# A change to a kernel

A Trainium2 kernel in raw Bass. Each change is traced through the code before it is run; then its result is given, and at the end why.

## The inputs

From the reference program:

~~~python
kernel_name = 'mk_vit_tower_d1_tok_img1024_r4_1e751f'
~~~

The reference program's inputs, by name, type and shape:

~~~text
x: float32 [2, 1, 1024, 256]
L0_tok_W1: float32 [256, 128]
L0_tok_b1: float32 [128]
L0_tok_W2: float32 [128, 1]
L0_tok_b2: float32 [1]
L0_attn_W_kv: float32 [256, 64]
L0_attn_g_kv: float32 [64]
L0_attn_W_kdec: float32 [64, 256]
L0_attn_W_vdec: float32 [64, 256]
L0_attn_W_q: float32 [256, 128]
L0_attn_W_qdec: float32 [128, 256]
L0_attn_W_krope: float32 [256, 512]
L0_attn_W_qrope: float32 [128, 512]
L0_attn_W_o: float32 [256, 256]
L0_ffn_gate_weight: float32 [8, 256]
L0_ffn_gate_up_proj: float32 [8, 512, 256]
L0_ffn_down_proj: float32 [8, 256, 256]
L0_ffn_similarity_matrix: float32 [8, 8]
~~~

## The kernel

This version passes the check below. Parts that the changes do not touch are left out, as marked.

~~~python
from contextlib import ExitStack
import concourse.bass as bass
from concourse import mybir
F32 = mybir.dt.float32
F32R = mybir.dt.float32r
ALU = mybir.AluOpType
ACT = mybir.ActivationFunctionType
AX = mybir.AxisListType
P = 128
B, T, D = 2, 1024, 256
TT = B * T // P
BT = T // P
DC = D // P
HEADS, CON, ROPE = 16, 16, 32
HD = CON + ROPE
J = 4
G = HEADS // J
KVR, QR = 64, 128
E, F = 8, 256
FC = F // P
TOKH = 128
W = 512
# ... lines 23 to 25 left out
class Chain:
    def __init__(self, eng, sem, base=0):
        self.eng, self.sem, self.base, self.n = eng, sem, base, 0
    def did(self, ins):
        self.n += 1
        ins.then_inc(self.sem, 1)
        return ins
    def settle(self):
        self.eng.wait_ge(self.sem, self.base + self.n)
# ... lines 35 to 37 left out
def three(pe, out, stat, mov, first=True, last=True):
    (sh, sl), (mh, ml) = stat, mov
    pe.matmul(out, sh, mh, start=first, stop=False)
    pe.matmul(out, sh, ml, start=False, stop=False)
    return pe.matmul(out, sl, mh, start=False, stop=last)
def prepare(nc, d, k):
    with ExitStack() as ctx:
        def sb(name, shape, dt=F32):
            return ctx.enter_context(nc.sbuf_tensor(name, shape, dt))
        def sem(name):
            return ctx.enter_context(nc.semaphore(name))
# ... lines 49 to 90 left out
        hid_ps, hid_ready, en_ps = sem("hid_ps"), sem("hid_ready"), sem("en_ps")
        diff_ready, exp_ready, var_ready, sd_ready = (sem(n) for n in ("diff_ready", "exp_ready", "var_ready", "sd_ready"))
        xn_ready, turned, hi_ready, lo_ready = (sem(n) for n in ("xn_ready", "turned", "hi_ready", "lo_ready"))
        low_split, const_ready, kv_ps, kv_sq, kv_mean, kv_sd = (sem(n) for n in (
            "low_split", "const_ready", "kv_ps", "kv_sq", "kv_mean", "kv_sd"))
        qc_ps, qc_hi, qc_lo = sem("qc_ps"), sem("qc_hi"), sem("qc_lo")
        kvn_ready, kv_turned, kv_hi, kv_split = sem("kvn_ready"), sem("kv_turned"), sem("kv_hi"), sem("kv_split")
        dve_step, pool_step, mask_in = sem("dve_step"), sem("pool_step"), sem("mask_in")
        with nc.Block() as block:
            @block.sync
            def _(sp):
# ... lines 102 to 106 left out
                sp.dma_start(b2[:], d["b2"].rearrange("(p a) -> p a", a=1).to_broadcast([P, 1])).then_inc(tok_w_in, 16)
# ... lines 108 to 110 left out
                sp.dma_start(gkv[:], d["g_kv"].rearrange("(a r) -> a r", a=1).to_broadcast([P, KVR])).then_inc(low_w_in, 16)
                sp.dma_start(wkr[:], d["W_krope"].rearrange("(c p) n -> p c n", p=P)).then_inc(dec_w_in, 16)
                sp.dma_start(wqx[:, :, 0:J * ROPE], d["W_qrope"].rearrange("p (g n) -> p g n", g=G)).then_inc(dec_w_in, 16)
                sp.dma_start(wqx[:, :, J * ROPE:J * HD], d["W_qdec"].rearrange("p (g n) -> p g n", g=G)).then_inc(dec_w_in, 16)
                for r in range(2):
                    rows = slice(r * KVR, (r + 1) * KVR)
                    sp.dma_start(wkx[rows, :, 0:J * CON], d["W_kdec"].rearrange("p (g n) -> p g n", g=G)).then_inc(dec_w_in, 16)
                    sp.dma_start(wkx[rows, :, J * CON:], d["W_vdec"].rearrange("p (g n) -> p g n", g=G)).then_inc(dec_w_in, 16)
                sp.dma_start(k["cos"][:], d["cos"].rearrange("(t p) r -> p t r", p=P)).then_inc(tab_in, 16)
                sp.dma_start(k["sin"][:], d["sin"].rearrange("(t p) r -> p t r", p=P)).then_inc(tab_in, 16)
                sp.wait_ge(tab_in, 32)
            @block.gpsimd
            def _(pool):
# ... lines 124 to 136 left out
                step.settle()
                pool.tensor_copy(k["ident_r"][:], k["ident"][:])
                pool.tensor_copy(k["mask_qk"][:], mask1[:])
                pool.tensor_copy(k["mask_kq"][:], mask2[:]).then_inc(const_ready, 1)
                pool.wait_ge(low_w_in, 48)
                step.did(pool.tensor_copy(wqh[:], wq[:]))
                step.did(pool.tensor_copy(wkvh[:], wkv[:]))
                step.settle()
                pool.tensor_tensor(wql[:], wq[:], wqh[:].bitcast(F32), ALU.subtract)
                pool.tensor_tensor(wkvl[:], wkv[:], wkvh[:].bitcast(F32), ALU.subtract).then_inc(low_split, 1)
                pool.wait_ge(dec_w_in, 16 * 7)
                for raw, name in ((wkr, "wkr"), (wqx, "wqx"), (wkx, "wkx")):
                    step.did(pool.tensor_copy(k[name + "h"][:], raw[:]))
                step.settle()
                for raw, name in ((wkr, "wkr"), (wqx, "wqx"), (wkx, "wkx")):
# ... lines 152 to 158 stand in the diff
                for i in range(4):
                    t = 4 * n + i
                    last = pe.matmul(ps[2][:, t:t + 1], hid[:, n % 2, i * P:(i + 1) * P], w2[:], start=True, stop=True)
                last.then_inc(en_ps, 1)
            @block.tensor
            def _(pe):
                pe.wait_ge(xT_in, 32)
                pe.wait_ge(tok_w_in, 64)
                for n in range(NW):
                    if n >= 2:
                        pe.wait_ge(hid_ready, n - 1)
                    for c in range(DC):
                        last = pe.matmul(ps[n % 2][:], w1[:, c, :], xT[:, c, n * W:(n + 1) * W],
# ... lines 172 to 177 left out
                for n in range(NW):
                    pe.wait_ge(xn_ready, 4 * n + 4)
                    for c in range(DC):
# ... lines 181 to 186 left out
                        last.then_inc(turned, 1)
                pe.wait_ge(low_split, 1)
                for n in range(NW):
                    pe.wait_ge(lo_ready, DC * n + 2)
                    cols = slice(n * W, (n + 1) * W)
                    for t in range(4 * n, 4 * n + 4):
                        tok = slice(t * P, (t + 1) * P)
# ... lines 194 to 212 left out
            def _(act):
# ... lines 214 to 220 left out
                act.activation(ex[:], de[:], ACT.Exp).then_inc(exp_ready, 1)
# ... lines 222 to 243 left out
            def _(dve):
# ... lines 245 to 251 left out
                dve.tensor_tensor(de[:], en[:], en[:], ALU.subtract).then_inc(diff_ready, 1)
# ... lines 253 to 267 left out
                dve.tensor_scalar(ve[:], mv[:, :, 1], 1e-5, None, ALU.add).then_inc(var_ready, 1)
# ... lines 269 to 271 left out
                for t in range(TT):
                    dve.tensor_scalar(xn[:, t, :], k["h"][:, t, :], mv[:, t, 0:1], rstd[:, t:t + 1],
                                      ALU.subtract, ALU.mult).then_inc(xn_ready, 1)
                for n in range(NW):
                    for c in range(DC):
                        m = n * DC + c
                        dve.wait_ge(hi_ready, m + 1)
                        dve.tensor_tensor(k["xl"][:, c, n * W:(n + 1) * W], ps[4 + m % 4][:],
                                          k["xh"][:, c, n * W:(n + 1) * W].bitcast(F32), ALU.subtract).then_inc(lo_ready, 1)
                for n in range(NW):
                    dve.wait_ge(qc_hi, n + 1)
                    dve.tensor_tensor(k["ql"][:, n * W:(n + 1) * W], ps[n % 2][:],
                                      k["qh"][:, n * W:(n + 1) * W].bitcast(F32), ALU.subtract).then_inc(qc_lo, 1)
# ... lines 285 to 287 left out
                dve.tensor_scalar(kvm[:], kvr[:], 1.0 / KVR, 1e-6, ALU.mult, ALU.add).then_inc(kv_mean, 1)
# ... lines 289 to 295 left out
                step.settle()
                for r in range(2):
                    last = dve.tensor_tensor(kvd[:, :, r * KVR:(r + 1) * KVR], kvn[:],
                                             gkv[:].rearrange("p (a r) -> p a r", a=1).to_broadcast([P, TT, KVR]), ALU.mult)
                last.then_inc(kvn_ready, 1)
                dve.wait_ge(const_ready, 1)
                for n in range(NW):
                    dve.wait_ge(kv_hi, n + 1)
                    dve.scalar_tensor_tensor(out=kvtmp(k, n), in0=kvhi[:, n % 2, :].bitcast(F32), scalar=lowrow[:, 0:1],
                                             in1=ps[4 + n][:], op0=ALU.mult, op1=ALU.add).then_inc(kv_split, 1)
def kvtmp(k, n):
    return k["kv"][:, n * W:(n + 1) * W]
def chunks():
    for t in range(BT):
        for ck in range(t // 4 + 1):
            yield t, ck, min(W, (t + 1) * P - ck * W)
def steps():
    for c in range(BT // 4):
        for kt in range(4 * c + 4):
# ... lines 315 to 322 stand in the diff
            return ctx.enter_context(nc.sbuf_tensor(name, shape, dt))
# ... lines 324 to 340 stand in the diff
        prep = [ctx.enter_context(nc.psum_tensor(f"prep{i}", [P, W], F32)) for i in range(2)]
        mxp = [ctx.enter_context(nc.psum_tensor(f"mxp{i}", [P, W], F32)) for i in range(2)]
        sc = [ctx.enter_context(nc.psum_tensor(f"sc{i}", [P, W], F32)) for i in range(2)]
# ... lines 344 to 572 stand in the diff
            return ctx.enter_context(nc.sbuf_tensor(name, shape, dt))
        def sem(name):
            return ctx.enter_context(nc.semaphore(name))
        att, h, ident = k["att"], k["h"], k["ident"]
        wo = sb("wo", [P, DC, D])
        attT = sb("attT", [P, DC, B * T])
        stats = sb("stats2", [P, TT, 6])
        mv = sb("mv2", [P, TT, 2])
        ve = sb("ve2", [P, TT])
        sd = sb("sd2", [P, TT])
        rstd = sb("rstd2", [P, TT])
        xn = att
        yT = attT
        yh = k["xh"]
        yl = k["xl"]
# ... lines 588 to 599 left out
        S = {n: sb("s_" + n, [P, TT]) for n in ("mx", "sum", "r", "m1", "m2", "c", "w1", "w2", "t")}
        rank = sb("rank", [P, E])
        M = {n: sb("m_" + n, [P, E, E]) for n in ("sim", "ms", "eq", "cd", "map", "id", "t")}
        V = {n: sb("v_" + n, [P, E]) for n in ("pres", "prim", "neg", "bs", "c", "go", "stay")}
# ... lines 604 to 607 left out
        (wo_in, gw_in, at_turned, at_ready, o_ps, h_ready, var_ready, sd_ready, xn_ready, y_turned, y_full, y_hi, y_lo,
         lg_ps, lg_max, ex_ready, pres_ready, pres_ps, cb_ready, w_split, gu_ps, sg_ready, hm_ready,
         hmh_ready, hml_ready, w_hi, dn_ps, acc_done, dve_step, pool_step, out_done, const2) = (sem(n) for n in (
# ... lines 611 to 614 left out
        ex_in = [sem(f"ex_in{u}") for u in range(2)]
        with nc.Block() as block:
            @block.sync
            def _(sp):
                sp.dma_start(wo[:], d["W_o"].rearrange("(c p) n -> p c n", p=P)).then_inc(wo_in, 16)
                sp.dma_start(gw[:], d["gateT"].rearrange("(c p) e -> p c e", p=P)).then_inc(gw_in, 16)
                sp.dma_start(M["sim"][:].rearrange("p a b -> p (a b)"),
                             d["sim"].rearrange("a b -> (a b)").rearrange("(o n) -> o n", o=1).to_broadcast([P, E * E])).then_inc(gw_in, 16)
                with sp.Fori(0, E // 2) as e2:
                    for u in range(2):
                        e = e2 * 2 + u
                        sp.wait_ge(w_split, 1 + e2 * 2 if u == 0 else e2 * 2)
                        sp.dma_start(gu[:, u], d["guT"][bass.ds(e, 1)].rearrange("o (c p) f -> p (o c) f", p=P)).then_inc(ex_in[u], 16)
                        sp.dma_start(dn[:, u], d["dnT"][bass.ds(e, 1)].rearrange("o (c p) f -> p (o c) f", p=P)).then_inc(ex_in[u], 16)
# ... lines 629 to 632 left out
            def _(pool):
                pool.iota(iot[:], pattern=[[-1, E]], base=E, channel_multiplier=0,
                          allow_small_or_imprecise_dtypes=True).then_inc(pool_step, 1)
# ... lines 636 to 648 left out
            def _(pe):
# ... lines 650 to 685 left out
                def up(e2, u, n):
                    it = e2 * (2 * NW) + u * NW + n
                    cols = slice(n * W, (n + 1) * W)
# ... lines 689 to 697 left out
                def down(e2, u, n):
# ... lines 699 to 701 left out
                    for i in range(4):
                        pe.wait_ge(acc_done, 1 + it)
                        tok = slice(i * P, (i + 1) * P)
# ... lines 705 to 715 left out
            def _(act):
# ... lines 717 to 729 left out
                for n in range(NW):
                    for c in range(DC):
                        m = n * DC + c
                        cols = slice(n * W, (n + 1) * W)
# ... lines 734 to 752 left out
            def _(dve):
                step = Chain(dve, dve_step)
                def did(ins):
                    step.did(ins)
                    step.settle()
# ... lines 758 to 774 left out
                for n in range(NW):
                    for c in range(DC):
                        m = n * DC + c
                        cols = slice(n * W, (n + 1) * W)
# ... lines 779 to 786 left out
                did(dve.tensor_reduce(S["mx"][:], lg, AX.X, ALU.max))
# ... lines 788 to 801 left out
                dve.tensor_reduce(V["pres"][:], R["f1"][:].rearrange("p t e -> p e t"), AX.X, ALU.add).then_inc(pres_ready, 1)
# ... lines 803 to 835 left out
                dve.tensor_reduce(R["cb"][:], prod[:], AX.X, ALU.add).then_inc(cb_ready, 1)
                dve.wait_ge(cb_ready, 1)
                head_start(dve, hm_ready, acc_done)
                with dve.Fori(0, E // 2) as e2:
                    for u in range(2):
                        for n in range(NW):
                            it = e2 * (2 * NW) + u * NW + n
                            r = n % 2
                            for fc in range(FC):
                                dve.wait_ge(sg_ready, it * FC + fc + 1)
                                dve.tensor_tensor(hm[:, r, fc, :], sg[:, r, fc, :], ps[2 * fc + 1][:], ALU.mult).then_inc(hm_ready, 1)
                            for fc in range(FC):
                                dve.wait_ge(hmh_ready, it * FC + fc + 1)
                                dve.tensor_tensor(hml[:, r, fc, :], hm[:, r, fc, :], hmh[:, r, fc, :].bitcast(F32), ALU.subtract).then_inc(hml_ready, 1)
                            for i in range(4):
                                t = 4 * n + i
                                dve.wait_ge(dn_ps, 1 + it * 4 + i + 1)
                                last = dve.scalar_tensor_tensor(out=h[:, t, :], in0=ps[4 + i][:, 0:D],
                                                                scalar=R["cb"][:, t, bass.ds(e2 * 2 + u, 1)], in1=h[:, t, :],
                                                                op0=ALU.mult, op1=ALU.add)
                            last.then_inc(acc_done, 1)
def tower(nc, d):
    with ExitStack() as ctx:
        def sb(name, shape, dt=F32):
            return ctx.enter_context(nc.sbuf_tensor(name, shape, dt))
        k = {
            "h": sb("h", [P, TT, D]),
            "cos": sb("cos", [P, BT, ROPE]), "sin": sb("sin", [P, BT, ROPE]),
# ... lines 864 to 870 stand in the diff
                return inner.enter_context(nc.sbuf_tensor(name, shape, dt))
            att = sb("att", [P, TT, D])
            k.update({
                "qh": sbi("qh", [P, B * T], F32R), "ql": sbi("ql", [P, B * T], F32R), "kv": sbi("kv", [P, B * T], F32R),
# ... lines 875 to 888 stand in the diff
            'L0_attn_W_vdec', 'L0_attn_W_q', 'L0_attn_W_qdec', 'L0_attn_W_krope', 'L0_attn_W_qrope', 'L0_attn_W_o']
def kernel(**inputs):
    import numpy as np
    import concourse.bacc as bacc
    from concourse.bass_utils import run_bass_kernel_spmd
    nc = bacc.Bacc("TRN2", target_bir_lowering=False, num_devices=1, dynamic_dma_scratch_size=1024)
    nc.disable_value_cache = True
    x = np.asarray(inputs["x"])
    tokens = x.reshape(B * T, D)
    arrays = {n.split("_", 2)[2]: np.ascontiguousarray(inputs[n]) for n in _WEIGHTS}
    arrays["x"] = np.ascontiguousarray(tokens)
    arrays["xT"] = np.ascontiguousarray(tokens.T)
    arrays["gateT"] = np.ascontiguousarray(np.asarray(inputs["L0_ffn_gate_weight"]).T)
# ... lines 902 to 904 left out
    inv_freq = 1.0 / 10000.0 ** (np.arange(0, ROPE, 2, dtype=np.float32) / ROPE)
    freqs = np.outer(np.arange(T, dtype=np.float32), inv_freq)
    arrays["cos"] = np.cos(np.concatenate([freqs, freqs], -1)).astype(np.float32)
# ... lines 908 to 914 left out
~~~

## The check

Each version is built for the chip and then run in the instruction-level simulator with its race detector on. The run must end, and the outputs must be finite and agree with the reference within bounds. A version can fail by a data race, a semaphore race, a deadlock, NaN or inf, wrong values, a read of memory that it has not written, or a refusal by the build. The simulator fills memory that was never written with NaN and refuses most reads of bytes that still belong to an earlier tile. The race detector takes semaphore waits and drains, with what follows from them, as order. Queue order serves between TensorE's matmuls and transposes, except in the row-tile case below; on another engine it does not order a compute instruction's write after an earlier compute instruction's read, whatever the distance. It also counts as data races, when nothing orders them, two engines on one PSUM bank and 32-partition quadrant, reads included; two matmuls from different row tiles of one tiling mode into one bank and quadrant; and two Pool instructions in which different Q7 cores both read or both write the same 16 partitions, the cores being counted from each operand's start partition. A wait on an engine's compute instruction covers its earlier compute instructions. Most reads of SBUF or PSUM bytes last written under another tensor's name are refused, padding included.

## Change 1, to the kernel above

~~~diff
--- before.py
+++ after.py
@@ -152,7 +152,7 @@
                     pool.tensor_tensor(k[name + "l"][:], raw[:], k[name + "h"][:].bitcast(F32), ALU.subtract)
                 step.did(pool.memset(k["vst"][:], 0.0))
                 step.settle()
-                step.did(pool.memset(k["vst"][:, :, :, CON:CON + 1], 1.0))
+                step.did(pool.memset(k["vst"][:, :, :, :, CON:CON + 1], 1.0))
                 step.settle()
             def energies(pe, n):
                 pe.wait_ge(hid_ready, n + 1)
@@ -315,8 +315,38 @@
             yield c, kt, max(0, kt - 4 * c) * P
 CH = list(chunks())
 ST = list(steps())
-NCH, NST = J * len(CH), len(ST)
-NSU = J * NST
+NC, NS = len(CH), len(ST)
+RAWS = 4
+PROBS = 4
+TILES = ((0, 3), (3, 6), (6, 8), (8, 8))
+def slot(tiles):
+    first_x, x = 2, 0
+    share = {7: 2, 8: 2}
+    where = dict(zip((2, 5, 8), range(*tiles)))
+    for u in range(NS):
+        yield "S", u
+        if u < 2:
+            yield "T", u
+        if u in where:
+            yield "P", where[u]
+        if u >= first_x:
+            for _ in range(share.get(u, 1)):
+                yield "X", x
+                x += 1
+        if u:
+            yield "V", u - 1
+    yield "V", NS - 1
+    yield "M", 0
+    yield "O", 0
+def slots(g, last):
+    for b in range(B):
+        half = g * 2 + b
+        final = last and b == B - 1
+        for j in range(J):
+            more = not (final and j == J - 1)
+            tiles = (0, 0) if final else TILES[j]
+            ev = [e for e in slot(tiles) if more or e[0] not in "TXM"]
+            yield half * J + j, half, j, b, ev
 def attention(nc, k):
     with ExitStack() as ctx:
         def sb(name, shape, dt=F32):
@@ -324,17 +354,17 @@
         def sem(name):
             return ctx.enter_context(nc.semaphore(name))
         SCALE = float(1.0 / (float(HD) ** 0.5))
-        raw = sb("raw", [P, 2, 7 * J * CON])
+        raw = sb("raw", [P, RAWS, 7 * J * CON])
         roc = sb("roc", [P, 2, 2 * J, ROPE])
         ros = sb("ros", [P, 2, 2 * J, ROPE])
         kraw = sb("kraw", [P, 2, J, HD])
-        qd = sb("qd", [P, BT, J, 2, HD])
-        khl = sb("khl", [P, BT, J, 2, HD], F32R)
-        prob = sb("prob", [P, 8, W])
-        mx = sb("mx", [P, J, BT])
-        mcol = sb("mcol", [P, J, BT, 2], F32R)
-        osb = sb("osb", [P, W])
-        rcp = sb("rcp", [P, 4, J])
+        qd = sb("qd", [P, 2, BT, J, 2, HD])
+        khl = sb("khl", [P, 2, BT, J, 2, HD], F32R)
+        prob = sb("prob", [P, PROBS, W])
+        mx = sb("mx", [P, 2, BT])
+        mcol = sb("mcol", [P, 2, BT, 2], F32R)
+        osb = sb("osb", [P, 2 * P])
+        rcp = sb("rcp", [P, BT])
         kst, qa, qb = k["kst"], k["qa"], k["qb"]
         xh, xl, qh, ql, kv, vst, att = (k[n] for n in ("xh", "xl", "qh", "ql", "kv", "vst", "att"))
         ident, ident_r, mask_qk, mask_kq = (k[n] for n in ("ident", "ident_r", "mask_qk", "mask_kq"))
@@ -344,229 +374,265 @@
         acc = ctx.enter_context(nc.psum_tensor("acc", [P, W], F32))
         otr = ctx.enter_context(nc.psum_tensor("otr", [P, W], F32))
         (proj_done, raw_ready, arr_ready, k_turned, q_turned, kst_ready, qa_ready, qb_ready, max_ps, max_taken,
-         mcol_ready, m_turned, mrow_ready, score_ps, exp_done, av_done, scores_done, o_taken, o_turned, att_ready,
-         pool_step, dve_step) = (sem(n) for n in (
+         mcol_ready, m_turned, mrow_ready, score_ps, exp_done, av_done, o_taken, o_turned, att_ready,
+         pool_step, dve_step, o_step) = (sem(n) for n in (
              "proj_done", "raw_ready", "arr_ready", "k_turned", "q_turned", "kst_ready", "qa_ready", "qb_ready",
              "max_ps", "max_taken", "mcol_ready", "m_turned", "mrow_ready", "score_ps", "exp_done", "av_done",
-             "scores_done", "o_taken", "o_turned", "att_ready", "at_pool_step", "at_dve_step"))
+             "o_taken", "o_turned", "att_ready", "at_pool_step", "at_dve_step", "o_step"))
+        def next_half(g, b):
+            return (g, 1) if b == 0 else (g + 1, 0)
         with nc.Block() as block:
             @block.tensor
             def _(pe):
-                def project(g, b, half):
-                    for t in range(BT):
-                        if t == 0:
-                            pe.wait_ge(kst_ready, 1 + 8 * half)
-                        elif t == 1:
-                            pe.wait_ge(qb_ready, 1 + 8 * half)
-                        else:
-                            pe.wait_ge(raw_ready, BT * half + t - 1)
-                        out = prep[t % 2]
-                        tok = slice((b * BT + t) * P, (b * BT + t + 1) * P)
-                        cols = bass.ds(g * J * ROPE, J * ROPE)
-                        for c in range(DC):
-                            three(pe, out[:, 0:J * ROPE], (xh[:, c, tok], xl[:, c, tok]),
-                                  (k["wkrh"][:, c, cols], k["wkrl"][:, c, cols]), c == 0, c == DC - 1)
-                        three(pe, out[:, J * ROPE:J * (ROPE + HD)], (qh[:, tok], ql[:, tok]),
-                              (k["wqxh"][:, bass.ds(g, 1), :], k["wqxl"][:, bass.ds(g, 1), :]))
-                        o = out[:, J * (ROPE + HD):7 * J * CON]
-                        pe.matmul(o, kv[:, tok], k["wkxh"][:, bass.ds(g, 1), :], start=True, stop=False)
-                        pe.matmul(o, kv[:, tok], k["wkxl"][:, bass.ds(g, 1), :], start=False, stop=True).then_inc(proj_done, 1)
-                def turn(half):
-                    pe.wait_ge(raw_ready, BT * half + BT)
-                    for m in range(2 * J):
-                        j, hh = m // 2, m % 2
-                        if j == 0:
-                            pe.wait_ge(arr_ready, 1 + BT * half + 4 * hh + 4)
-                        if m:
-                            pe.wait_ge(kst_ready, 1 + 8 * half + m)
+                def project(g, b, n, t, turned):
+                    if t >= 2:
+                        pe.wait_ge(raw_ready, n * BT + (t - 1))
+                    if turned is not None:
+                        pe.wait_ge(kst_ready, 1 + turned)
+                        pe.wait_ge(qb_ready, 1 + turned)
+                    out = prep[t % 2]
+                    tok = slice((b * BT + t) * P, (b * BT + t + 1) * P)
+                    cols = bass.ds(g * J * ROPE, J * ROPE)
+                    for c in range(DC):
+                        three(pe, out[:, 0:J * ROPE], (xh[:, c, tok], xl[:, c, tok]),
+                              (k["wkrh"][:, c, cols], k["wkrl"][:, c, cols]), c == 0, c == DC - 1)
+                    three(pe, out[:, J * ROPE:J * (ROPE + HD)], (qh[:, tok], ql[:, tok]),
+                          (k["wqxh"][:, bass.ds(g, 1), :], k["wqxl"][:, bass.ds(g, 1), :]))
+                    o = out[:, J * (ROPE + HD):7 * J * CON]
+                    pe.matmul(o, kv[:, tok], k["wkxh"][:, bass.ds(g, 1), :], start=True, stop=False)
+                    pe.matmul(o, kv[:, tok], k["wkxl"][:, bass.ds(g, 1), :], start=False, stop=True).then_inc(proj_done, 1)
+                def turn(hd, j, b, hh, projected):
+                    pe.wait_ge(raw_ready, projected)
+                    pe.wait_ge(kst_ready, 1 + hd * 2 + hh)
+                    for i in range(4):
+                        last = pe.transpose(prep[0][0:2 * HD, i * P:(i + 1) * P],
+                                            khl[:, b, 4 * hh + i, j].rearrange("p a r -> p (a r)").bitcast(F32), ident[:])
+                    last.then_inc(k_turned, 1)
+                    pe.wait_ge(qb_ready, 1 + hd * 2 + hh)
+                    for i in range(4):
+                        last = pe.transpose(prep[1][0:2 * HD, i * P:(i + 1) * P],
+                                            qd[:, b, 4 * hh + i, j].rearrange("p a r -> p (a r)"), ident[:])
+                    last.then_inc(q_turned, 1)
+                def maximum(hd, r, x):
+                    t, ck, w = CH[x]
+                    pe.wait_ge(kst_ready, 1 + hd * 2 + (1 + t // 4))
+                    pe.wait_ge(qb_ready, 1 + hd * 2 + (1 + t // 4))
+                    if x < 2:
+                        pe.wait_ge(mrow_ready, 1 + hd * 2)
+                    else:
+                        pe.wait_ge(max_taken, 1 + hd * NC + (x - 1))
+                    out = mxp[x % 2]
+                    q = slice(t * P, (t + 1) * P)
+                    diagonal = ck == t // 4
+                    keys = kst[0:2 * HD, r, ck * W:ck * W + w]
+                    pe.matmul(out[:, 0:w], qa[0:2 * HD, r, q], keys, start=True, stop=False)
+                    last = pe.matmul(out[:, 0:w], qb[0:2 * HD, r, q], keys, start=False, stop=not diagonal)
+                    if diagonal:
+                        last = pe.matmul(out[:, w - P:w], ident_r[:], mask_qk[:], start=False, stop=True)
+                    last.then_inc(max_ps, 1)
+                def turn_maxima(hd, r):
+                    pe.wait_ge(mcol_ready, hd + 1)
+                    for hh in range(2):
                         for i in range(4):
-                            last = pe.transpose(prep[0][0:2 * HD, i * P:(i + 1) * P],
-                                                khl[:, 4 * hh + i, j].rearrange("p a r -> p (a r)").bitcast(F32), ident[:])
-                        last.then_inc(k_turned, 1)
-                        if m:
-                            pe.wait_ge(qb_ready, 1 + 8 * half + m)
-                        for i in range(4):
-                            last = pe.transpose(prep[1][0:2 * HD, i * P:(i + 1) * P],
-                                                qd[:, 4 * hh + i, j].rearrange("p a r -> p (a r)"), ident[:])
-                        last.then_inc(q_turned, 1)
-                def maxima(half):
-                    for j in range(J):
-                        pe.wait_ge(kst_ready, 1 + 8 * half + 2 * j + 2)
-                        pe.wait_ge(qb_ready, 1 + 8 * half + 2 * j + 2)
-                        for i, (t, ck, w) in enumerate(CH):
-                            x = len(CH) * j + i
-                            pe.wait_ge(max_taken, 1 + NCH * half + max(x - 1, 0))
-                            out = mxp[x % 2]
-                            q = slice(t * P, (t + 1) * P)
-                            diagonal = ck == t // 4
-                            keys = kst[0:2 * HD, j, ck * W:ck * W + w]
-                            pe.matmul(out[:, 0:w], qa[0:2 * HD, j, q], keys, start=True, stop=False)
-                            last = pe.matmul(out[:, 0:w], qb[0:2 * HD, j, q], keys, start=False, stop=not diagonal)
-                            if diagonal:
-                                last = pe.matmul(out[:, w - P:w], ident_r[:], mask_qk[:], start=False, stop=True)
-                            last.then_inc(max_ps, 1)
-                def turn_maxima(half):
-                    pe.wait_ge(mcol_ready, half + 1)
-                    for m in range(2 * J):
-                        j, hh = m // 2, m % 2
-                        pe.wait_ge(mrow_ready, 1 + 8 * half + max(m - 1, 0))
-                        for i in range(4):
-                            last = pe.transpose(mxp[m % 2][0:2, i * P:(i + 1) * P],
-                                                mcol[:, j, 4 * hh + i, :].bitcast(F32), ident[:])
+                            last = pe.transpose(mxp[hh][0:2, i * P:(i + 1) * P],
+                                                mcol[:, r, 4 * hh + i, :].bitcast(F32), ident[:])
                         last.then_inc(m_turned, 1)
-                def score(half, s):
-                    c, kt, lo = ST[s]
-                    for j in range(J):
-                        x = J * s + j
-                        if kt == 0:
-                            pe.wait_ge(mrow_ready, 1 + 8 * half + 2 * j + c + 1)
-                        pe.wait_ge(exp_done, 1 + NSU * half + max(x - 1, 0))
-                        q = slice(c * W + lo, (c + 1) * W)
-                        key = slice(kt * P, (kt + 1) * P)
-                        out = sc[x % 2]
-                        diagonal = kt >= 4 * c
-                        pe.matmul(out[:, lo:W], kst[:, j, key], qa[:, j, q], start=True, stop=False)
-                        last = pe.matmul(out[:, lo:W], kst[0:2 * HD, j, key], qb[0:2 * HD, j, q], start=False, stop=not diagonal)
-                        if diagonal:
-                            last = pe.matmul(out[:, lo:lo + P], ident_r[:], mask_kq[:], start=False, stop=True)
-                        last.then_inc(score_ps, 1)
-                def values(half, s):
-                    c, kt, lo = ST[s]
-                    pe.wait_ge(exp_done, 1 + NSU * half + J * (s + 1))
+                def score(hd, r, u):
+                    c, kt, lo = ST[u]
                     if kt == 0:
-                        pe.wait_ge(o_taken, 1 + 2 * half + c)
-                    for j in range(J):
-                        last = pe.matmul(acc[32 * j:32 * j + 32, lo:W], vst[:, kt, j, :], prob[:, (J * s + j) % 8, lo:W],
-                                         start=(kt == 0), stop=(kt == 4 * c + 3))
+                        pe.wait_ge(mrow_ready, 1 + hd * 2 + (c + 1))
+                    pe.wait_ge(exp_done, 1 + hd * NS + (u - 1) if u else 1 + hd * NS)
+                    q = slice(c * W + lo, (c + 1) * W)
+                    key = slice(kt * P, (kt + 1) * P)
+                    out = sc[u % 2]
+                    diagonal = kt >= 4 * c
+                    pe.matmul(out[:, lo:W], kst[:, r, key], qa[:, r, q], start=True, stop=False)
+                    last = pe.matmul(out[:, lo:W], kst[0:2 * HD, r, key], qb[0:2 * HD, r, q], start=False, stop=not diagonal)
+                    if diagonal:
+                        last = pe.matmul(out[:, lo:lo + P], ident_r[:], mask_kq[:], start=False, stop=True)
+                    last.then_inc(score_ps, 1)
+                def values(hd, j, b, u):
+                    c, kt, lo = ST[u]
+                    pe.wait_ge(exp_done, 1 + hd * NS + (u + 1))
+                    if u == 0:
+                        pe.wait_ge(o_taken, 1 + hd)
+                    for i in range(lo // P, 4):
+                        last = pe.matmul(acc[32 * i:32 * i + 32, c * P:(c + 1) * P], vst[:, b, kt, j, :],
+                                         prob[:, u % PROBS, i * P:(i + 1) * P], start=(kt == 0), stop=(kt == 4 * c + i))
                     last.then_inc(av_done, 1)
-                def turn_outputs(half, c):
-                    pe.wait_ge(o_taken, 1 + 2 * half + c + 1)
-                    pe.wait_ge(att_ready, 1 + 2 * half + c)
-                    for i in range(4):
-                        last = pe.transpose(otr[:, i * P:(i + 1) * P], osb[:, i * P:(i + 1) * P], ident[:])
+                def turn_output(hd):
+                    pe.wait_ge(o_taken, 1 + hd + 1)
+                    pe.wait_ge(att_ready, 1 + hd)
+                    for c in range(2):
+                        last = pe.transpose(otr[:, c * P:(c + 1) * P], osb[:, c * P:(c + 1) * P], ident[:])
                     last.then_inc(o_turned, 1)
+                def group(g, last):
+                    for hd, half, j, b, events in slots(g, last):
+                        ng, nb = next_half(g, b)
+                        nj, tb = (j + 1, b) if j < J - 1 else (0, nb)
+                        for what, i in events:
+                            if what == "S":
+                                score(hd, j % 2, i)
+                            elif what == "V":
+                                values(hd, j, b, i)
+                            elif what == "T":
+                                if j == J - 1 and i == 0:
+                                    pe.wait_ge(arr_ready, 1 + half * BT + 2 * BT)
+                                turn(hd + 1, nj, tb, i, half * BT + (BT + TILES[j][0]))
+                            elif what == "X":
+                                maximum(hd + 1, nj % 2, i)
+                            elif what == "M":
+                                turn_maxima(hd + 1, nj % 2)
+                            elif what == "P":
+                                project(ng, nb, half + 1, i, hd * 2 + 4)
+                            else:
+                                turn_output(hd)
                 head_start(pe, k_turned, q_turned, av_done, o_turned)
-                with pe.Fori(0, G) as g:
-                    for b in range(B):
-                        half = g * 2 + b
-                        project(g, b, half)
-                        turn(half)
-                        maxima(half)
-                        turn_maxima(half)
-                        for s in range(NST):
-                            score(half, s)
-                            if s:
-                                values(half, s - 1)
-                            if s == 5:
-                                turn_outputs(half, 0)
-                        values(half, NST - 1)
-                        turn_outputs(half, 1)
+                for t in range(BT):
+                    project(0, 0, 0, t, None)
+                pe.wait_ge(arr_ready, 1 + BT)
+                for hh in range(2):
+                    turn(0, 0, 0, hh, BT)
+                for x in range(NC):
+                    maximum(0, 0, x)
+                turn_maxima(0, 0)
+                with pe.Fori(0, G - 1) as g:
+                    group(g, False)
+                group(G - 1, True)
             @block.scalar
             def _(act):
-                def raws(half):
-                    for t in range(BT):
-                        act.wait_ge(proj_done, BT * half + t + 1)
-                        act.wait_ge(arr_ready, 1 + BT * half + max(t - 1, 0))
-                        act.activation(raw[:, t % 2, :], prep[t % 2][:, 0:7 * J * CON], ACT.Copy).then_inc(raw_ready, 1)
-                def operands(half):
-                    act.wait_ge(av_done, 1 + NST * half)
-                    for m in range(2 * J):
-                        j, hh = m // 2, m % 2
-                        cols = slice(hh * W, (hh + 1) * W)
-                        act.wait_ge(k_turned, 1 + 8 * half + m + 1)
-                        act.activation(kst[0:2 * HD, j, cols], prep[0][0:2 * HD, :], ACT.Copy).then_inc(kst_ready, 1)
-                        act.wait_ge(q_turned, 1 + 8 * half + m + 1)
-                        act.activation(qa[0:2 * HD, j, cols], prep[1][0:2 * HD, :], ACT.Copy).then_inc(qa_ready, 1)
-                def exps(half):
-                    for s, (c, kt, lo) in enumerate(ST):
-                        act.wait_ge(av_done, 1 + NST * half + max(s - 1, 0))
-                        for j in range(J):
-                            x = J * s + j
-                            act.wait_ge(score_ps, NSU * half + x + 1)
-                            act.activation(prob[:, x % 8, lo:W], sc[x % 2][:, lo:W], ACT.Exp, scale=SCALE).then_inc(exp_done, 1)
+                def take_raw(n, t):
+                    act.wait_ge(proj_done, n * BT + (t + 1))
+                    if not (isinstance(n, int) and n * BT + t < RAWS):
+                        act.wait_ge(arr_ready, 1 + n * BT + (t + 1 - RAWS))
+                    act.activation(raw[:, t % RAWS, :], prep[t % 2][:, 0:7 * J * CON], ACT.Copy).then_inc(raw_ready, 1)
+                def operands(hd, r, hh):
+                    cols = slice(hh * W, (hh + 1) * W)
+                    act.wait_ge(k_turned, 1 + hd * 2 + (hh + 1))
+                    if not (isinstance(hd, int) and hd < 2):
+                        act.wait_ge(av_done, 1 + hd * NS - NS)
+                    act.activation(kst[0:2 * HD, r, cols], prep[0][0:2 * HD, :], ACT.Copy).then_inc(kst_ready, 1)
+                    act.wait_ge(q_turned, 1 + hd * 2 + (hh + 1))
+                    act.activation(qa[0:2 * HD, r, cols], prep[1][0:2 * HD, :], ACT.Copy).then_inc(qa_ready, 1)
+                def exponential(hd, u):
+                    lo = ST[u][2]
+                    act.wait_ge(score_ps, hd * NS + (u + 1))
+                    if not (isinstance(hd, int) and hd * NS + u < PROBS):
+                        act.wait_ge(av_done, 1 + hd * NS + (max(0, u + 1 - PROBS)))
+                    act.activation(prob[:, u % PROBS, lo:W], sc[u % 2][:, lo:W], ACT.Exp, scale=SCALE).then_inc(exp_done, 1)
+                def group(g, last):
+                    for hd, half, j, b, events in slots(g, last):
+                        for what, i in events:
+                            if what == "S":
+                                exponential(hd, i)
+                            elif what == "T":
+                                operands(hd + 1, (j + 1) % 2, i)
+                            elif what == "P":
+                                take_raw(half + 1, i)
                 head_start(act, kst_ready, exp_done)
-                with act.Fori(0, G) as g:
-                    for b in range(B):
-                        half = g * 2 + b
-                        raws(half)
-                        operands(half)
-                        exps(half)
+                for t in range(BT):
+                    take_raw(0, t)
+                for hh in range(2):
+                    operands(0, 0, hh)
+                with act.Fori(0, G - 1) as g:
+                    group(g, False)
+                group(G - 1, True)
             @block.gpsimd
             def _(pool):
-                PSTEP = 2 * BT
+                def arrange(n, b):
+                    PSTEP = 2 * BT
+                    if not (isinstance(n, int) and n < 2):
+                        pool.wait_ge(k_turned, 1 + n * (2 * J) - 2 * J)
+                        pool.wait_ge(q_turned, 1 + n * (2 * J) - 2 * J)
+                        pool.wait_ge(av_done, 1 + n * (NS * J) - NS * J)
+                    for t in range(BT):
+                        u, w = t % 2, t % RAWS
+                        pool.wait_ge(raw_ready, n * BT + (t + 1))
+                        rope = raw[:, w, 0:2 * J * ROPE].rearrange("p (h r) -> p h r", r=ROPE)
+                        cos = k["cos"][:, t:t + 1, :].to_broadcast([P, 2 * J, ROPE])
+                        pool.tensor_tensor(roc[:, u], rope, cos, ALU.mult)
+                        for lo, hi in ((0, ROPE // 2), (ROPE // 2, 0)):
+                            sin = k["sin"][:, t:t + 1, lo:lo + ROPE // 2].to_broadcast([P, 2 * J, ROPE // 2])
+                            pool.tensor_tensor(ros[:, u, :, lo:lo + ROPE // 2], rope[:, :, hi:hi + ROPE // 2], sin, ALU.mult)
+                        q0, k0, v0 = 2 * J * ROPE, 2 * J * ROPE + J * CON, 2 * J * ROPE + 2 * J * CON
+                        for r in range(2):
+                            pool.tensor_copy(qd[:, b, t, :, r, 0:CON], raw[:, w, q0:k0].rearrange("p (h r) -> p h r", r=CON))
+                        keys = raw[:, w, k0:v0].rearrange("p (h r) -> p h r", r=CON)
+                        pool.tensor_copy(kraw[:, u, :, 0:CON], keys)
+                        pool.tensor_copy(khl[:, b, t, :, 0, 0:CON], keys)
+                        pool.tensor_copy(vst[:, b, t, :, 0:CON],
+                                         raw[:, w, v0:].rearrange("p (h r) -> p h r", r=CON)).then_inc(pool_step, 1)
+                        pool.wait_ge(pool_step, n * PSTEP + (2 * t + 1))
+                        for r in range(2):
+                            pool.tensor_tensor(qd[:, b, t, :, r, CON:HD], roc[:, u, J:2 * J], ros[:, u, J:2 * J], ALU.add)
+                        pool.tensor_tensor(kraw[:, u, :, CON:HD], roc[:, u, 0:J], ros[:, u, 0:J], ALU.add)
+                        pool.tensor_tensor(khl[:, b, t, :, 0, CON:HD], roc[:, u, 0:J], ros[:, u, 0:J],
+                                           ALU.add).then_inc(pool_step, 1)
+                        pool.wait_ge(pool_step, n * PSTEP + (2 * t + 2))
+                        pool.tensor_tensor(khl[:, b, t, :, 1, :], kraw[:, u], khl[:, b, t, :, 0, :].bitcast(F32),
+                                           ALU.subtract).then_inc(arr_ready, 1)
                 head_start(pool, arr_ready)
-                with pool.Fori(0, G) as g:
-                    for b in range(B):
-                        half = g * 2 + b
-                        pool.wait_ge(q_turned, 1 + 8 * half)
-                        pool.wait_ge(k_turned, 1 + 8 * half)
-                        pool.wait_ge(av_done, 1 + NST * half)
-                        for t in range(BT):
-                            u = t % 2
-                            pool.wait_ge(raw_ready, BT * half + t + 1)
-                            rope = raw[:, u, 0:2 * J * ROPE].rearrange("p (h r) -> p h r", r=ROPE)
-                            cos = k["cos"][:, t:t + 1, :].to_broadcast([P, 2 * J, ROPE])
-                            pool.tensor_tensor(roc[:, u], rope, cos, ALU.mult)
-                            for lo, hi in ((0, ROPE // 2), (ROPE // 2, 0)):
-                                sin = k["sin"][:, t:t + 1, lo:lo + ROPE // 2].to_broadcast([P, 2 * J, ROPE // 2])
-                                last = pool.tensor_tensor(ros[:, u, :, lo:lo + ROPE // 2], rope[:, :, hi:hi + ROPE // 2], sin, ALU.mult)
-                            q0, k0, v0 = 2 * J * ROPE, 2 * J * ROPE + J * CON, 2 * J * ROPE + 2 * J * CON
-                            for r in range(2):
-                                pool.tensor_copy(qd[:, t, :, r, 0:CON], raw[:, u, q0:k0].rearrange("p (h r) -> p h r", r=CON))
-                            pool.tensor_copy(kraw[:, u, :, 0:CON], raw[:, u, k0:v0].rearrange("p (h r) -> p h r", r=CON))
-                            pool.tensor_copy(khl[:, t, :, 0, 0:CON], raw[:, u, k0:v0].rearrange("p (h r) -> p h r", r=CON))
-                            pool.tensor_copy(vst[:, t, :, 0:CON], raw[:, u, v0:].rearrange("p (h r) -> p h r", r=CON)).then_inc(pool_step, 1)
-                            pool.wait_ge(pool_step, PSTEP * half + 2 * t + 1)
-                            for r in range(2):
-                                pool.tensor_tensor(qd[:, t, :, r, CON:HD], roc[:, u, J:2 * J], ros[:, u, J:2 * J], ALU.add)
-                            pool.tensor_tensor(kraw[:, u, :, CON:HD], roc[:, u, 0:J], ros[:, u, 0:J], ALU.add)
-                            pool.tensor_tensor(khl[:, t, :, 0, CON:HD], roc[:, u, 0:J], ros[:, u, 0:J],
-                                               ALU.add).then_inc(pool_step, 1)
-                            pool.wait_ge(pool_step, PSTEP * half + 2 * t + 2)
-                            pool.tensor_tensor(khl[:, t, :, 1, :], kraw[:, u], khl[:, t, :, 0, :].bitcast(F32),
-                                               ALU.subtract).then_inc(arr_ready, 1)
+                arrange(0, 0)
+                with pool.Fori(0, G - 1) as g:
+                    arrange(g * 2 + 1, 1)
+                    arrange(g * 2 + 2, 0)
+                arrange(2 * G - 1, 1)
             @block.vector
             def _(dve):
-                DSTEP = 2 + 2
+                def low_queries(hd, r, hh):
+                    cols = slice(hh * W, (hh + 1) * W)
+                    dve.wait_ge(qa_ready, hd * 2 + (hh + 1))
+                    dve.tensor_tensor(qb[0:2 * HD, r, cols], prep[1][0:2 * HD, :],
+                                      qa[0:2 * HD, r, cols].bitcast(F32), ALU.subtract).then_inc(qb_ready, 1)
+                def maximum(hd, x):
+                    t, ck, w = CH[x]
+                    dve.wait_ge(max_ps, hd * NC + (x + 1))
+                    dve.tensor_reduce(k["pmax"][:, ck, t:t + 1], mxp[x % 2][:, 0:w], AX.X, ALU.max).then_inc(max_taken, 1)
+                def maxima(hd, r):
+                    dve.wait_ge(max_taken, 1 + hd * NC + NC)
+                    dve.tensor_tensor(mx[:, r], k["pmax"][:, 0, :], k["pmax"][:, 1, :], ALU.max).then_inc(dve_step, 1)
+                    dve.wait_ge(dve_step, hd * 2 + 1)
+                    dve.tensor_scalar(mcol[:, r, :, 0], mx[:, r], -1.0, None, ALU.mult).then_inc(dve_step, 1)
+                    dve.wait_ge(dve_step, hd * 2 + 2)
+                    dve.scalar_tensor_tensor(out=mcol[:, r, :, 1], in0=mx[:, r], scalar=-1.0,
+                                             in1=mcol[:, r, :, 0].bitcast(F32), op0=ALU.mult, op1=ALU.subtract).then_inc(mcol_ready, 1)
+                def max_rows(hd, r):
+                    for hh in range(2):
+                        dve.wait_ge(m_turned, hd * 2 + (hh + 1))
+                        dve.tensor_copy(qa[2 * HD:2 * HD + 2, r, hh * W:(hh + 1) * W], mxp[hh][0:2, :]).then_inc(mrow_ready, 1)
+                def group(g, last):
+                    for hd, half, j, b, events in slots(g, last):
+                        for what, i in events:
+                            if what == "T":
+                                low_queries(hd + 1, (j + 1) % 2, i)
+                            elif what == "X":
+                                maximum(hd + 1, i)
+                            elif what == "M":
+                                maxima(hd + 1, (j + 1) % 2)
+                        dve.wait_ge(av_done, 1 + hd * NS + NS)
+                        dve.wait_ge(o_turned, 1 + hd)
+                        dve.tensor_copy(osb[:], acc[:, 0:2 * P]).then_inc(o_taken, 1)
+                        if ("M", 0) in events:
+                            max_rows(hd + 1, (j + 1) % 2)
+                        dve.wait_ge(o_turned, 1 + hd + 1)
+                        o = otr[:, 0:2 * P].rearrange("p (t r) -> p t r", t=BT)
+                        dve.wait_ge(att_ready, 1 + hd)
+                        dve.reciprocal(rcp[:], o[:, :, CON]).then_inc(o_step, 1)
+                        dve.wait_ge(o_step, hd + 1)
+                        dst = att[:, b * BT:(b + 1) * BT, bass.ds((g * J + j) * CON, CON)]
+                        dve.tensor_tensor(dst, o[:, :, 0:CON],
+                                          rcp[:].rearrange("p (t a) -> p t a", a=1).to_broadcast([P, BT, CON]),
+                                          ALU.mult).then_inc(att_ready, 1)
                 head_start(dve, qb_ready, max_taken, mrow_ready, o_taken, att_ready)
-                with dve.Fori(0, G) as g:
-                    for b in range(B):
-                        half = g * 2 + b
-                        step = Chain(dve, dve_step, DSTEP * half)
-                        for m in range(2 * J):
-                            j, hh = m // 2, m % 2
-                            cols = slice(hh * W, (hh + 1) * W)
-                            dve.wait_ge(qa_ready, 8 * half + m + 1)
-                            dve.tensor_tensor(qb[0:2 * HD, j, cols], prep[1][0:2 * HD, :],
-                                              qa[0:2 * HD, j, cols].bitcast(F32), ALU.subtract).then_inc(qb_ready, 1)
-                        for j in range(J):
-                            for i, (t, ck, w) in enumerate(CH):
-                                x = len(CH) * j + i
-                                dve.wait_ge(max_ps, NCH * half + x + 1)
-                                dve.tensor_reduce(k["pmax"][:, j, ck, t:t + 1], mxp[x % 2][:, 0:w], AX.X, ALU.max).then_inc(max_taken, 1)
-                        dve.wait_ge(max_taken, 1 + NCH * half + NCH)
-                        step.did(dve.tensor_tensor(mx[:], k["pmax"][:, :, 0, :], k["pmax"][:, :, 1, :], ALU.max))
-                        step.settle()
-                        step.did(dve.tensor_scalar(mcol[:, :, :, 0], mx[:], -1.0, None, ALU.mult))
-                        step.settle()
-                        dve.scalar_tensor_tensor(out=mcol[:, :, :, 1], in0=mx[:], scalar=-1.0,
-                                                 in1=mcol[:, :, :, 0].bitcast(F32), op0=ALU.mult, op1=ALU.subtract).then_inc(mcol_ready, 1)
-                        for m in range(2 * J):
-                            j, hh = m // 2, m % 2
-                            dve.wait_ge(m_turned, 8 * half + m + 1)
-                            dve.tensor_copy(qa[2 * HD:2 * HD + 2, j, hh * W:(hh + 1) * W], mxp[m % 2][0:2, :]).then_inc(mrow_ready, 1)
-                        for c in range(2):
-                            dve.wait_ge(av_done, 1 + NST * half + (4, 12)[c])
-                            dve.wait_ge(o_turned, 1 + 2 * half + c)
-                            dve.tensor_copy(osb[:], acc[:]).then_inc(o_taken, 1)
-                            dve.wait_ge(o_turned, 1 + 2 * half + c + 1)
-                            o = otr[:].rearrange("p (i j r) -> p i j r", i=4, j=J)
-                            step.did(dve.reciprocal(rcp[:], o[:, :, :, CON]))
-                            step.settle()
-                            dst = att[:, b * BT + 4 * c:b * BT + 4 * c + 4, bass.ds(g * J * CON, J * CON)]
-                            dve.tensor_tensor(dst.rearrange("p i (j r) -> p i j r", j=J), o[:, :, :, 0:CON],
-                                              rcp[:].rearrange("p i (j a) -> p i j a", a=1).to_broadcast([P, 4, J, CON]),
-                                              ALU.mult).then_inc(att_ready, 1)
+                for hh in range(2):
+                    low_queries(0, 0, hh)
+                for x in range(NC):
+                    maximum(0, x)
+                maxima(0, 0)
+                max_rows(0, 0)
+                with dve.Fori(0, G - 1) as g:
+                    group(g, False)
+                group(G - 1, True)
 def experts(nc, d, k):
     with ExitStack() as ctx:
         def sb(name, shape, dt=F32):
@@ -864,7 +930,7 @@
             "ident": sb("ident", [P, P]), "ident_r": sb("ident_r", [P, P], F32R),
             "mask_qk": sb("mask_qk", [P, P], F32R), "mask_kq": sb("mask_kq", [P, P], F32R),
             "xh": sb("xh", [P, DC, B * T], F32R), "xl": sb("xl", [P, DC, B * T], F32R),
-            "pmax": sb("pmax", [P, J, 2, BT]),
+            "pmax": sb("pmax", [P, 2, BT]),
         }
         with ExitStack() as inner:
             def sbi(name, shape, dt=F32):
@@ -875,14 +941,14 @@
                 "wkrh": sbi("wkrh", [P, DC, HEADS * ROPE], F32R), "wkrl": sbi("wkrl", [P, DC, HEADS * ROPE], F32R),
                 "wqxh": sbi("wqxh", [P, G, J * HD], F32R), "wqxl": sbi("wqxl", [P, G, J * HD], F32R),
                 "wkxh": sbi("wkxh", [P, G, 2 * J * CON], F32R), "wkxl": sbi("wkxl", [P, G, 2 * J * CON], F32R),
-                "vst": sbi("vst", [P, BT, J, 32]),
-                "kst": sbi("kst", [2 * HD + 2, J, T], F32R),
+                "vst": sbi("vst", [P, 2, BT, J, 32]),
+                "kst": sbi("kst", [2 * HD + 2, 2, T], F32R),
                 "att": att,
             })
             k["ones_rows"] = k["kst"][2 * HD:2 * HD + 2, :, :]
             prepare(nc, d, k)
-            k["qa"] = sbi("qa", [2 * HD + 2, J, T], F32R)
-            k["qb"] = sbi("qb", [2 * HD, J, T], F32R)
+            k["qa"] = sbi("qa", [2 * HD + 2, 2, T], F32R)
+            k["qb"] = sbi("qb", [2 * HD, 2, T], F32R)
             attention(nc, k)
         experts(nc, d, k)
 _WEIGHTS = ['L0_tok_W1', 'L0_tok_b1', 'L0_tok_W2', 'L0_tok_b2', 'L0_attn_W_kv', 'L0_attn_g_kv', 'L0_attn_W_kdec',
~~~

### Trace

1. The diff, hunk by hunk:
 - The `vst` memset gains an axis.
 - `NC`, `NS`, `RAWS`, `PROBS`, `TILES`, `slot` and `slots` are new. They fix an event order per head.
 - Buffers: `raw` has 4 slots, `qd`/`khl`/`vst` are doubled by b, `prob` goes from 8 to 4 slots, `mx`/`mcol`/`kst`/`qa`/`qb` have 2 head slots, and `osb`, `rcp` and `pmax` are smaller.
 - Semaphores: `scores_done` is removed and `o_step` is added.
 - PE, ACT and DVE bodies are rewritten per head, and Pool's per half. Each has a prologue, `Fori(0, G - 1)` and a final part: `group(G - 1, True)` on PE, ACT and DVE, `arrange(2 * G - 1, 1)` on Pool.

2. Shapes and space. HD = 48, so 2*HD = 96 and `kst`/`qa` hold 98 partitions. `vst` is `[P, 2, BT, J, 32]`, and the five-index memset matches it. Bytes per partition: raw +3584, qd +12288, khl +12288, vst +4096, prob -8192, osb -1024, kst/qa/qb -8192 each. The net is slightly below the old total, so space does not grow.

3. The event list. CH has 4 + 8 = 12 entries and ST has 4 + 8 = 12. X starts at u=2, giving 10 trips with two doubled (u=7, 8), which is 12 X events. S, T, S, T, V then continue. Tiles per half: 0-2, 3-5, 6-7, none, which is 8.

4. Are the score and exp slots guarded? `score` u waits `exp_done` for 1 + hd*12 + (u-1), so exp u-2 has left sc[u%2]. At u=0 it waits for every exp of the earlier heads. `exponential` waits `av_done` 1 + hd*12 + (u-3) for prob slot u%4. At u=4 that is one values step, namely the reader of slot 0. The guards hold.

5. Are the head slots guarded? `operands(hd)` waits `av_done` 1 + (hd-1)*12, so heads up to hd-2 have finished with kst/qa slot r. DVE writes qb after `qa_ready`, which follows that wait. `max_rows(hd+1)` comes after `av_done` 1 + hd*12 + 12. The score at kt=0 waits `mrow_ready` 1 + 2*hd + c + 1. Each reuse is covered.

6. Is mxp guarded? `maximum` with x < 2 waits `mrow_ready` 1 + 2*hd, which means the previous head's rows have been copied. With x=2 it waits `max_taken` 1 + 12*hd + 1, so the x=0 reduction is done. `turn_maxima` waits `mcol_ready`, after every reduction. One bank never has two engines on it here.

7. Do the acc quadrants keep their sums? For c, quadrant i receives kt = 0..4c+i, and `start` is at kt=0. The Trainium skill's PSUM page says that `first_mm` clears bits over the bank in the written quadrants, not data. The c=1 start clears the c=0 bits only after the c=0 group in that quadrant is complete, and that data is not added to again. After the transpose, column 32*t + d lies at t = 4c + i, as `o` reads it. `osb` is written from all 256 acc columns, each of them computed. The values are correct.

8. Pool: `arrange(n)` waits `k_turned`/`q_turned` 1 + 8(n-1) and `av_done` 1 + 48(n-1), which covers half n-2, the last user of slot b. roc, ros and kraw of t are reused at t+2, after the `pool_step` waits of t+1. For n=2, b=0 the waits are 9, 9 and 49, which half 0 supplies. The wait for `arr_ready` in `take_raw` frees raw slot t%4: n=1, t=4 needs 1 + 8 + 1 = 10, so tile 0 of half 1 is arranged. This holds.

9. prep between projections and turns. `project` with t=0 waits kst/qb_ready 1 + 2*hd + 4, so both turns of head hd+1 have been copied out. `turn` waits `raw_ready` for `projected`, passed as `half * BT + (BT + TILES[j][0])`. In half 0:
 - j=0 needs 8, all of half 0's tiles.
 - j=1 needs 11, since tiles 0, 1, 2 were projected under j=0.
 - j=2 needs 14.
 - j=3 needs 16, all of half 1.
The increments match while every half projects the next one.

10. Does the final half supply those counts? In `slots`, `final = last and b == B - 1` and `tiles = (0, 0) if final else TILES[j]`. Then `range(0, 0)` is empty, `where` is empty, and no "P" event exists for half 7, on PE or ACT. The event filter keeps "T" whenever `more` is true, which is j = 0, 1, 2. PE still calls `turn` with `TILES[j][0]` from the unconditional table.

11. Total of `raw_ready`. Its only increment is in `take_raw`. The prologue gives 8. The groups give halves 1 to 7: three loop trips with two halves of 8 each (48), then b=0 of the last group (8). The sum is 8 + 48 + 8 = 64. `head_start(act, kst_ready, exp_done)` does not name it.

12. Waits in half 7: 56 + 8 + TILES[j][0]. j=0: 64, met. j=1: 56 + 8 + 3 = 67, above 64. j=2: 70. The PE queue stops at `pe.wait_ge(raw_ready, 67)` in `turn` for head 30, just after issuing S0 of head 29.

13. Could another engine raise it? ACT in head 29 takes exp 0, then waits `k_turned` for head 30, which PE never issues. DVE waits `qa_ready` for it. Pool has finished `arrange(7, 1)`. No increment of `raw_ready` is left in any stream, so the wait is unsatisfiable on every schedule.

14. Remaining places: `turn_output` waits `o_taken` and `att_ready`, and DVE waits `o_step` hd+1 before using rcp; both balance. `arr_ready` at j=3 needs 1 + 8*half + 16, supplied for halves 0 to 6; half 7 has no T at j=3.

15. Weighing: the traced accesses of earlier heads are ordered, and nothing printed points to a build refusal. The certain fault is the wait for 67 on a semaphore that ends at 64. The forecast is that the run stops in the last half without finishing.

Verdict before the run: it deadlocks (chance of passing: 3 in 100).

### Result

The version deadlocked.

~~~text
DeadlockException: Deadlock detected!
simulate(): machine quiescent with 17 timeline(s) still parked — deadlock:
  core 0 I-11654: parked on SemWait { wait: SyncWait { sync_type: semaphore, id: 134, ant_name: Some("raw_ready"), wait_mode: sem_ge_imm, wait_value: Some(67), wait_reg: None }, receive_overhead_ns: 12 }
  core 0 I-15652: parked on SemWait { wait: SyncWait { sync_type: semaphore, id: 136, ant_name: Some("k_turned"), wait_mode: sem_ge_imm, wait_value: Some(62), wait_reg: None }, receive_overhead_ns: 4 }
  core 0 I-19454: parked on SemWait { wait: SyncWait { sync_type: semaphore, id: 139, ant_name: Some("qa_ready"), wait_mode: sem_ge_imm, wait_value: Some(61), wait_reg: None }, receive_overhead_ns: 7 }
[cut]
~~~

## Trying a fix

Steps 10 to 13 found this: I-11654 is PE's wait for `raw_ready` 67. I-15652 (`k_turned` 62) and I-19454 (`qa_ready` 61) are ACT and DVE waiting for head 30's turn. The target must leave out unprojected tiles; extra projections would have no half to serve.

~~~diff
--- before.py
+++ after.py
@@ -479,5 +479,6 @@
                                 if j == J - 1 and i == 0:
                                     pe.wait_ge(arr_ready, 1 + half * BT + 2 * BT)
-                                turn(hd + 1, nj, tb, i, half * BT + (BT + TILES[j][0]))
+                                ahead = 0 if last and b == B - 1 else TILES[j][0]
+                                turn(hd + 1, nj, tb, i, half * BT + (BT + ahead))
                             elif what == "X":
                                 maximum(hd + 1, nj % 2, i)
~~~

In the final half every turn now waits for `raw_ready` 64, the exact total, which covers every copy out of `prep`. Earlier halves keep 8, 11, 14 and 16 beyond their base. Heads 30 and 31 then run for the first time. Their other counts follow the same formulas as earlier heads, and no buffer grows. What remains is a late fault or wrong values that the deadlock hid. Chance of passing: 90 in 100.

The patched version passed the check.

The pass confirms that the one wait was what parked the run, and that heads 30 and 31 finish; the patched version was not run on a chip. The patch cures the fault: 64 counts every copy of a projected tile out of `prep` into `raw`, so the wait still keeps the turns behind the projections in both banks. It does not cover every copy out of `prep`, as the try said: the copies into `kst`, `qa` and `qb` are counted by other semaphores, and the waits for `kst_ready` and `qb_ready` in `turn`, which the patch leaves alone, guard those. It gives up no overlap and no part of the change. `slots` could instead yield the first element of its own `tiles`, so that both uses read one value.

## Why change 1 failed

The deciding rule, that a `wait_ge` above the final count of a semaphore that is only ever incremented never passes, follows from the code. The Trainium skill's page on debugging hangs lists unsatisfiable semaphore waits as a cause, so a chip would hang too (not run). Before the change, each half projected its own eight tiles and `turn(half)` waited for `BT * half + BT`, a count that every half supplied itself.

The trace in hindsight. Steps 10 to 12 decided it and hold; step 13 rightly placed ACT and DVE behind the same head. `head_start` is called on printed lines but its body is left out; step 11 leaned only on the printed arguments, and the parked wait agrees. The wait for 70 was never reached. The first run got as far as head 29, and the patched version, with only this wait altered, passes; that supports, for the simulator, the slot, bank and accumulation answers of steps 4 to 9. No second fault showed.

To carry over. When a software pipeline's last iteration drops its producer events, total each semaphore over prologue, loop and final part, and compare it with every wait still issued there, especially one whose target comes from an unconditional table.
